# A change to a kernel

A Trainium2 kernel in raw Bass for eight cores. Each change is traced through the code before it is run; then its result is given, and at the end why.

## The inputs

From the reference program:

~~~python
kernel_name = 'mk_macaron_d1_jaxref_2048_02b817'
def setup_inputs(seed: int = 0):
    np.random.seed(seed)
    _w = jnp.asarray
    def _L0_attn_setup():
        import jax, jax.numpy as jnp
        import numpy as np
        HIDDEN = 2048
        NUM_HEADS = 16
        HEAD_DIM = 128
        WINDOW = 1024
        ROPE_THETA = 10000.0
        B, L = (1, 4096)
        def _apply_rotary(x, cos, sin):
            d2 = x.shape[-1] // 2
            x1, x2 = (x[..., :d2], x[..., d2:])
            return jnp.concatenate([x1 * cos - x2 * sin, x2 * cos + x1 * sin], axis=-1)
        key = jax.random.key(seed)
        k0, k1, k2, k3, k4 = jax.random.split(key, 5)
        s = 1.0 / np.sqrt(HIDDEN)
        return {'hidden_states': jax.random.normal(k0, (B, L, HIDDEN), dtype=jnp.float32), 'wq': jax.random.normal(k1, (HIDDEN, NUM_HEADS * HEAD_DIM), dtype=jnp.float32) * s, 'wk': jax.random.normal(k2, (HIDDEN, NUM_HEADS * HEAD_DIM), dtype=jnp.float32) * s, 'wv': jax.random.normal(k3, (HIDDEN, NUM_HEADS * HEAD_DIM), dtype=jnp.float32) * s, 'wo': jax.random.normal(k4, (NUM_HEADS * HEAD_DIM, HIDDEN), dtype=jnp.float32) * s}
    _L0_attn_in = _L0_attn_setup()
    def _L0_ffn_setup():
        import jax, jax.numpy as jnp
        import numpy as np
        TOP_K = 2
        SCALING = 32.0 / 16.0
        key = jax.random.key(seed)
        k1, k2, k3, k4 = jax.random.split(key, 4)
        B, S, D = (4, 2048, 2048)
        E, R = (8, 16)
        x = jax.random.normal(k1, (B, S, D), dtype=jnp.float32)
        gate_w = jax.random.normal(k2, (E, D), dtype=jnp.float32) * 0.02
        lora_A = jax.random.normal(k3, (E, R, D), dtype=jnp.float32) * 0.02
        lora_B = jax.random.normal(k4, (E, D, R), dtype=jnp.float32) * 0.02
        return {'x': x, 'gate_w': gate_w, 'lora_A': lora_A, 'lora_B': lora_B}
    _L0_ffn_in = _L0_ffn_setup()
    _d = {
        "L0_attn_hidden_states": _L0_attn_in["hidden_states"],
        "L0_attn_wq": _L0_attn_in["wq"],
        "L0_attn_wk": _L0_attn_in["wk"],
        "L0_attn_wv": _L0_attn_in["wv"],
        "L0_attn_wo": _L0_attn_in["wo"],
        "L0_ffn_gate_w": _L0_ffn_in["gate_w"],
        "L0_ffn_lora_A": _L0_ffn_in["lora_A"],
        "L0_ffn_lora_B": _L0_ffn_in["lora_B"],
    }
    _x0 = _d["L0_attn_hidden_states"]
    _d["L0_attn_hidden_states"] = jax.random.normal(jax.random.fold_in(jax.random.key(seed), 1), (4, 4096, 2048), dtype=_x0.dtype)
    del _x0
    return _d
~~~

## The kernel

This version passes the check below. Parts that the changes do not touch are left out, as marked.

~~~python
import numpy as np
import ml_dtypes
import concourse.bass as bass
import concourse.mybir as mybir
from concourse.bass_utils import run_bass_kernel_spmd
from concourse.bass import AP
from collections import namedtuple
from contextlib import ExitStack
F32 = mybir.dt.float32
BF16 = mybir.dt.bfloat16
U8 = mybir.dt.uint8
U32 = mybir.dt.uint32
# ... lines 13 to 15 left out
BSZ, SEQ, D = 4, 4096, 2048
# ... lines 17 to 42 left out
def _host_prepare(x, wq, wk, wv, wo, gate_w, lora_A, lora_B):
    r_, c_ = np.arange(128)[:, None], np.arange(128)[None, :]
    gA = np.ascontiguousarray(
        np.concatenate([np.asarray(gate_w).T.astype(np.float32, copy=False),
                        np.asarray(lora_A).reshape(ER, D).T.astype(np.float32, copy=False)],
                       axis=1).reshape(NCH, 128, GAW).transpose(1, 0, 2).reshape(128, NCH * GAW))
    bstack = np.ascontiguousarray(
        np.asarray(lora_B).transpose(0, 2, 1).reshape(ER, D).astype(np.float32, copy=False))
    shared = dict(wq=np.asarray(wq, np.float32), wk=np.asarray(wk, np.float32),
                  wv=np.asarray(wv, np.float32), wo=np.asarray(wo, np.float32),
                  gA=gA, bstack=bstack, ident=bf(np.eye(128)),
                  m_c=bf(np.where(c_ <= r_, 0.0, NEG)),
                  m_sel=(c_ > r_).astype(np.uint8),
                  m_wt=bf(r_ > c_), m_ct=bf(r_ <= c_))
    x = np.asarray(x, np.float32)
    in_maps = []
    for b in range(BSZ):
        for r in range(2):
            R = ROLES[r]
            t0 = FIRST[r] - R.OFF
            xe = np.zeros((MAXT, 128, D), np.float32)
            xe[0:R.NT] = x[b, t0 * 128:(t0 + R.NT) * 128].reshape(R.NT, 128, D)
            c2, s2 = _rope_tables(t0 * 128 + np.arange(MAXT * 128))
            in_maps.append(dict(shared, x_ext=xe, c2=c2, s2=s2,
                                role=np.array([[r]], np.uint32)))
    return in_maps
SEMS = (
    "ld_id", "ld_cst", "ld_tmp", "eps", "ld_tab", "ld_ga", "ld_bs", "ld_x0", "ld_x1", "ld_x2", "ld_x3", "ld_x4",
    "ld_s0", "ld_s1", "ld_s2", "ld_s3", "cast_w", "ld_wv3", "ld_wq0", "ld_wq1", "ld_wq2",
    "cast_qa", "cast_qd", "cast_o", "ld_wo0", "ld_wo1", "ld_wo2", "ld_wo3",
    "ld_un0", "ld_un1", "ld_u0", "ld_u1", "ld_c0", "ld_c1", "ld_qs0", "ld_qs1", "ld_os0", "ld_os1",
    "ld_k0", "ld_k1", "ld_k2", "ld_k3", "ld_v0", "ld_v1", "ld_v2", "ld_v3",
    "st_k0", "st_k1", "st_k2", "st_v0", "st_v1", "st_v2", "st_v3",
    "st_c", "st_un0", "st_un1", "st_un2", "st_un3", "st_un4",
    "st_q0", "st_q1", "st_o0", "st_o1", "st_y0", "st_y1",
    "x_mm", "x_ev", "t_xn", "t_un", "t_k0", "t_k1", "t_k2", "t_q0", "t_q1", "t_q2", "t_q3",
# ... lines 79 to 85 stand in the diff
)
Sems = namedtuple("Sems", SEMS)
class Kern:
    def __init__(self, nc, ctx):
        self.nc = nc
        dt = lambda n, s, d, k: nc.dram_tensor(n, s, d, kind=k).ap()
        self.roled = dt("role", [1, 1], U32, "ExternalInput")
        self.xd = dt("x_ext", [MAXT, 128, D], F32, "ExternalInput")
        self.wqd = dt("wq", [D, D], F32, "ExternalInput")
        self.wkd = dt("wk", [D, D], F32, "ExternalInput")
        self.wvd = dt("wv", [D, D], F32, "ExternalInput")
        self.wod = dt("wo", [D, D], F32, "ExternalInput")
        self.gAd = dt("gA", [128, NCH * GAW], F32, "ExternalInput")
        self.bsd = dt("bstack", [ER, D], F32, "ExternalInput")
        self.c2d = dt("c2", [128, MAXT * 64], F32, "ExternalInput")
        self.s2d = dt("s2", [128, MAXT * 64], F32, "ExternalInput")
        self.idd = dt("ident", [128, 128], BF16, "ExternalInput")
        self.mcd = dt("m_c", [128, 128], BF16, "ExternalInput")
        self.seld = dt("m_sel", [128, 128], U8, "ExternalInput")
        self.mwtd = dt("m_wt", [128, 128], BF16, "ExternalInput")
        self.mctd = dt("m_ct", [128, 128], BF16, "ExternalInput")
        self.yd = dt("y", [MAXQ, 128, D], F32, "ExternalOutput")
        self.kTd = dt("kT_s", [MAXT, 128, D], BF16, "Internal")
        self.vs = dt("v_s", [MAXT, 128, D], BF16, "Internal")
        self.cTd = dt("cT_s", [MAXQ, 128, ER], BF16, "Internal")
        self.unTs = dt("unT_s", [MAXQ, 128, D], BF16, "Internal")
# ... lines 112 to 123 left out
        self.s2_sb = tab[:, MAXT * 64:2 * MAXT * 64]
        self.cu = [tab[:, 2048 + 128 * j:2176 + 128 * j] for j in range(2)]
        self.uq = [tab[:, 1024 * j:1024 * j + 1024].bitcast(F32) for j in range(2)]
        self.gA_sb = sb("gA_sb", [128, NCH * GAW], BF16)
        self.bs_sb = sb("bs_sb", [128, D], BF16)
        self.w1 = sb("w1", [128, NCH * D], BF16)
        self.w2 = sb("w2", [128, NCH * D], BF16)
        self.xu = two("xu", [128, D], F32)
        wk = sb("work", [128, 24064], BF16)
        v = lambda a, n: wk[:, a:a + n]
        self.unT = [v(2048 * j, 2048) for j in range(G)]
        self.xn = [v(10240 + 2048 * j, 2048) for j in range(2)]
        self.xnT = v(14336, 2048)
        self.k_sb = [v(16384 + 512 * j, 512) for j in range(4)]
        self.rt_a = [v(18432 + 1024 * j, 512) for j in range(2)]
        self.rt_b = [v(18944 + 1024 * j, 512) for j in range(2)]
        self.v_sb = [v(20480 + 512 * j, 512) for j in range(4)]
        self.kT = [v(22528 + 512 * j, 512) for j in range(3)]
        self.xw = [self.w2[:, 4096 * j:4096 * j + 4096].bitcast(F32) for j in range(1, 4)]
        self.stage = [self.w2[:, 16384 + 4096 * j:20480 + 4096 * j].bitcast(F32) for j in range(4)]
        self.pT = [v(PTW * j, PTW) for j in range(PTB)]
        self.p = [v(20480, 1024), v(21504, 1024), v(6912, 1024)]
        self.p += [self.xu[1][:, 512 * j:512 * j + 512].bitcast(BF16) for j in range(2)]
        self.xk = [self.xu[0][:, 512 * j:512 * j + 512].bitcast(BF16) for j in range(2)]
        self.xv = [self.xu[0][:, 1024 + 512 * j:1536 + 512 * j].bitcast(BF16) for j in range(2)]
        self.wqs = [self.xu[0][:], self.xu[1][:], v(12288, 4096).bitcast(F32)]
# ... lines 150 to 155 stand in the diff
        self.q_sb = [v(16384 + 512 * j, 512) for j in range(4)]
        self.x3 = v(16384, 2048)
        self.x3T = v(18432, 2048)
        self.o_sb = [v(22528 + 512 * j, 512) for j in range(3)]
        self.eps = sb("eps_sb", [128, 1], F32)
        self.stat = two("stat", [128, 24], F32)
        self.mv = two("mv", [128, 2], F32)
        self.lnv = two("lnv", [128, 1], F32)
        self.warm = sb("warm", [128, 1], F32)
        self.rstd = two("rstd", [128, 1], F32)
        self.nmr = sb("nmr", [128, 1], F32)
        self.top = sb("top", [128, 8], F32)
        self.nt0 = sb("nt0", [128, 1], F32)
        self.gden = sb("gden", [128, 1], F32)
        self.grd = sb("grd", [128, 1], F32)
        self.p8 = sb("p8", [128, 8], F32)
        self.pm8 = sb("pm8", [128, 8], F32)
        self.g_sb = sb("g_sb", [128, GAW], F32)
        self.ch = sb("ch", [128, ER], BF16)
        self.chT = sb("chT", [128, 128], BF16)
        self.nm = sb("nm", [128, 4], F32)
        self.sums = sb("sums", [128, 16], F32)
        self.rcp = sb("rcp", [128, 16], F32)
        self.ps = ctx.enter_context(nc.psum_tensor("ps_all", [128, 4096], F32))
        self.S = Sems(*[ctx.enter_context(nc.semaphore(n)) for n in SEMS])
        S = self.S
# ... lines 182 to 195 left out
        self.st_y = (S.st_y0, S.st_y1)
# ... lines 197 to 205 left out
    def x(self, f):
        return self.xw[f - 2] if 2 <= f < G else self.xu[f % 2][:]
# ... lines 208 to 254 left out
    return [u[0:1], u[1:2], u[2:3], u[3:4]] if d >= 2 else [[], u[0:1], u[1:2], []]
def v_unit(R, t, qd):
    if t < G:
        return 4 * G + qd * G + t
    if t < R.NT - 4:
        return 8 * t + 4 + qd
    return 8 * (R.NT - 4) + 16 + 4 * qd + (t - (R.NT - 4))
def v_order(R, t, qd):
    if t < G:
        return qd * G + t
    if t < R.NT - 4:
        return 4 * t + qd
    return 4 * (R.NT - 4) + 4 * qd + (t - (R.NT - 4))
def kv_bank(r):
    return r % 3 if r < 4 * G else r % 6
def count(n, d, k):
    return len(range(d, n, k))
def tx(f):
    return 2 * f - 1 if f else 0
def tu(f):
    return 2 * f + 2 if f < G - 1 else 2 * G - 1
def ln1(f):
    return 2 * f if f else 1
def ln2(R, f):
    return 2 * f + 3 if f < R.NT - 1 else 2 * R.NT
def masked(R, a):
# ... lines 281 to 286 stand in the diff
    full = e >= 8
    kv = list(range(e - 7, e + 1)) if full else list(range(0, e + 1))
    return ph, e, kv, full
def last_use(R, m):
    ph, t = divmod(m, R.NT)
    return ph * R.NQ + min(t + 8, R.NT - 1) - R.OFF
def tp_slots(R):
    return range(8 * (R.NQ - 1), 8 * (R.NQ + 1) + 4)
def two_banks(R, n):
    return len(tile_of(R, n // 8)[2]) > 4
def tp_wide(R, k):
    return len([n for n in tp_slots(R)[:k] if two_banks(R, n)])
def p_slot(K, R, n):
    tp = tp_slots(R)
    if n < tp[0]:
        return K.p[n % 5], K.t_p[n % 5], n // 5
    if n in tp:
        return K.p[(n - tp[0]) % 3], None, None
    k = n - tp[-1] - 1
    return K.p[k % 3], K.t_r[k % 3], k // 3
def p_free(e, K, R, n):
    tp = tp_slots(R)
    _, sem, k = p_slot(K, R, n)
    if n in tp:
        j = n - tp[0]
        if j < 3:
# ... lines 313 to 336 left out
def pe_gate(e, K, F, bank, xnT):
    S = K.S
# ... lines 339 to 341 left out
    i.then_inc(S.g_mm, 1)
def pe_c(e, K, F, bank):
    S = K.S
# ... lines 345 to 351 left out
    S = K.S
# ... lines 353 to 360 left out
def pe_t(e, K, n, src, ln):
    S = K.S
    e.wait_ge(S.ln_ap, ln)
# ... lines 364 to 376 left out
    S = K.S
# ... lines 378 to 384 left out
    S = K.S
# ... lines 386 to 410 left out
    S = K.S
# ... lines 412 to 481 left out
    S = K.S
# ... lines 483 to 497 left out
def region(K, n):
    return K.ps[:, (n % 2) * 1024:(n % 2) * 1024 + 1024]
def pe_scores(e, K, R, a, h):
    S = K.S
# ... lines 502 to 522 left out
    if j >= 0 and h in (1, 2):
        e.wait_ge(S.x3_ev, 2 * j + h)
# ... lines 525 to 551 left out
    S = K.S
# ... lines 553 to 577 left out
    S = K.S
# ... lines 579 to 599 left out
    S = K.S
# ... lines 601 to 616 left out
            if h in (5, 7):
                pe_av(e, K, R, a, h // 2 - 2)
def pe_o(e, K, R, i, qd, c0, c1):
    S = K.S
    g, quad = 4 * i + qd, 2 * (R.NQ + i)
    if c0 == 0:
        e.wait_ge(K.ld_wo[qd], 64)
        if g < 2:
            p_evicted(e, K, R, len(tp_slots(R)))
        if g >= 2:
            e.wait_ge(S.o_add, g - 1)
        if g >= 9:
            e.wait_ge(S.y_add, 4 * R.NT + g - 8)
    if c0 == 0 and qd == 0:
        e.wait_ge(K.ld_os[i % 2], 16 * (i // 2 + 1))
        o_left(e, K, quad)
    for c in range(c0, c1):
        if c == 12 and qd == 0:
            o_left(e, K, quad + 1)
        m = e.matmul(K.bank(5 + g % 2), K.oT[i % 2][:, c * 128:(c + 1) * 128],
                     K.w(K.w1, qd, c), start=(c == 0), stop=False)
    if c1 == NCH:
        if qd == 0:
            e.wait_ge(K.ld_c[i % 2], 16 * (i // 2 + 1))
        e.matmul(K.bank(5 + g % 2), K.cu[i % 2], K.bs_sb[:, qd * 512:(qd + 1) * 512],
                 start=False, stop=True).then_inc(S.o_mm, 1)
# ... lines 643 to 648 stand in the diff
                     K.x3[:, (8 * x + c) * 128:(8 * x + c + 1) * 128], K.id_sb[:],
                     start=True, stop=True)
    m.then_inc(S.x3_mm, 1)
# ... lines 652 to 658 stand in the diff
                     K.gA_sb[:, c * GAW:(c + 1) * GAW], start=(c == 0), stop=(c == NCH - 1))
    i.then_inc(S.g_mm, 1)
def pe_c_b(e, K, R, j, n):
    S = K.S
    region_free(e, K, R, n)
    e.wait_ge(S.g_ch, R.NT + j + 1)
    e.matmul(region(K, n + 1)[:, 0:128], K.ch[:], K.id_sb[:],
             start=True, stop=True).then_inc(S.c_mm, 1)
def pe_y_b(e, K, R, j, s):
    S = K.S
    n = 4 * j + s
    if s == 0:
        e.wait_ge(S.c_ev, R.NT + j + 1)
    e.wait_ge(S.o_add, min(n + 8, 4 * R.NQ))
    if n >= 2:
        e.wait_ge(S.y_add, 4 * R.NT + n - 1)
    pe_y(e, K, s, 6 - s % 2)
def pe_phase_b2(e, K, R):
    S = K.S
    for i in range(R.NQ + 4):
        a = R.NQ + i
        att = i < R.NQ
        o2, o1 = 0 <= i - 2 < R.NQ, 0 <= i - 1 < R.NQ
        y4, f3 = 0 <= i - 4 < R.NQ, 0 <= i - 3 < R.NQ
        for h in range(8):
            n = 8 * a + h
            if att:
                pe_scores(e, K, R, a, h)
            pe_p(e, K, R, n - 2)
            c0, c1, c2 = (9, 11, 16) if h % 2 else (0, 2, 9)
            if h < 6 and o2:
                pe_o(e, K, R, i - 2, 1 + h // 2, c0, c1)
            if f3 and h < 2:
# ... lines 692 to 698 stand in the diff
            if h == 6 and o1:
                pe_o(e, K, R, i - 1, 0, 0, 4)
            if h == 6 and f3:
                pe_c_b(e, K, R, i - 3, n)
            if h == 6 and o1:
                pe_o(e, K, R, i - 1, 0, 4, 10)
            if h == 7 and o1:
# ... lines 706 to 711 stand in the diff
                pe_av(e, K, R, a, h // 2 - 2)
def dve_bn(e, K, L, xu, q):
    e.bn_stats(K.stat[L % 2][:, 6 * q:6 * q + 6],
               xu[:, q * 512:(q + 1) * 512]).then_inc(K.S.ln_st, 1)
def dve_aggr(e, K, L):
    S = K.S
    e.wait_ge(S.ln_st, 4 * L + 4)
    e.bn_aggr(K.mv[L % 2][:], K.stat[L % 2][:]).then_inc(S.ln_var, 1)
def dve_apply(e, K, L, xu, out):
    dve_aggr(e, K, L)
    e.wait_ge(K.S.ln_rstd, L + 1)
    e.tensor_scalar(out, xu, K.mv[L % 2][:, 0:1], K.rstd[L % 2][:, 0:1],
                    ALU.subtract, ALU.mult).then_inc(K.S.ln_ap, 1)
def dve_ln1(e, K, f):
    S = K.S
    K.x_landed(e, f)
    for q in range(4):
        dve_bn(e, K, ln1(f) - 1, K.x(f), q)
    if 1 <= f <= G:
        e.wait_ge(S.x_mm, 4 * tx(f - 1) + 4)
    elif f > G:
        e.wait_ge(S.t_xn, 16 * (f - G))
    dve_apply(e, K, ln1(f) - 1, K.x(f), K.xn[0])
def dve_ln2(e, K, R, f):
    S = K.S
    if 1 <= f <= G:
# ... lines 738 to 741 left out
def dve_top(e, K, own, lg):
    own.inc(e.max(K.top[:], lg))
    own.last(e)
    e.tensor_single_scalar(K.nt0[:], K.top[:, 0:1], -1.0, ALU.mult).then_inc(K.S.g_top, 1)
def dve_gates(e, K, own, F, lg, hh):
    S = K.S
    e.wait_ge(S.g_ex, F + 1)
    own.inc(e.scalar_tensor_tensor(K.pm8[:], lg, K.top[:, 1:2], K.p8[:], ALU.is_ge, ALU.mult,
                                   accum_out=K.gden[:, 0:1]))
    own.last(e)
    own.inc(e.reciprocal(K.grd[:], K.gden[:]))
    own.last(e)
    if F >= 1:
        e.wait_ge(S.c_mm, F)
    c8 = K.pm8[:]
    cbc = AP(c8.tensor, c8.offset, [list(c8.ap[0]), [1, 8], [0, 16]])
    e.scalar_tensor_tensor(K.ch[:].rearrange("p (x r) -> p x r", x=8),
                           hh.rearrange("p (x r) -> p x r", x=8), K.grd[:, 0:1], cbc,
                           ALU.mult, ALU.mult).then_inc(S.g_ch, 1)
def dve_gates_a(e, K, own, f):
    e.wait_ge(K.S.g_mm, f + 1)
    dve_top(e, K, own, K.bank(6, 0, 8))
    dve_gates(e, K, own, f, K.bank(6, 0, 8), K.bank(6, 8, GAW))
def dve_y(e, K, R, f, s):
    S = K.S
    e.wait_ge(S.y_mm, 4 * f + s + 1)
    x = K.x(f)[:, s * 512:(s + 1) * 512]
    e.tensor_add(x, x, K.bank(7 - s % 2)).then_inc(S.y_add, 1)
    e.wait_ge(S.y_add, 4 * f + s + 1)
    dve_bn(e, K, ln2(R, f) - 1, K.x(f), s)
def dve_y_out(e, K, R, j, s):
# ... lines 773 to 781 stand in the diff
    off = t * 64
    csl, ssl = K.c2_sb[:, off:off + 64], K.s2_sb[:, off:off + 64]
    cbc = AP(csl.tensor, csl.offset, [list(csl.ap[0]), [0, 4], [0, 2], [1, 64]])
    sbc = AP(ssl.tensor, ssl.offset, [list(ssl.ap[0]), [0, 4], [0, 2], [1, 64]])
    rot = AP(src.tensor, src.offset + 64, [list(src.ap[0]), [128, 4], [-64, 2], [1, 64]])
    x4 = lambda v: v.rearrange("p (h x j) -> p h x j", h=4, x=2)
    half = lambda v, x: AP(v.tensor, v.offset + 64 * x, [list(v.ap[0]), [128, 4], [1, 64]])
    ta, tb = K.rt_a[r % 2], K.rt_b[r % 2]
    e.tensor_tensor(x4(ta), x4(src), cbc, ALU.mult).then_inc(S.rope_t, 1)
    e.tensor_tensor(x4(tb), rot, sbc, ALU.mult).then_inc(S.rope_t, 1)
    e.wait_ge(S.rope_t, 3 * r + 2)
    e.tensor_tensor(half(src, 0), half(ta, 0), half(tb, 0), ALU.add).then_inc(S.rope_t, 1)
    e.tensor_tensor(half(src, 1), half(ta, 1), half(tb, 1), ALU.subtract).then_inc(S.rope, 1)
def dve_rope_k(e, K, R, t, qd):
    e.wait_ge(K.S.ld_tab, 32)
    e.wait_ge(K.S.kv_ev, k_unit(R, t, qd) + 1)
    r = k_order(t, qd)
    dve_rope(e, K, r, t, K.k_sb[r % 4])
def dve_front(e, K, R, own, f):
    dve_gates_a(e, K, own, f)
    dve_ln1(e, K, f + 1)
    for s in range(4):
        dve_y(e, K, R, f, s)
    dve_ln2(e, K, R, f)
WQBUF = (0, 1, 2, 0, 1, 2, 0, 1, 2, 0, 1, 0, 1, 0, 1, 0)
def wq_before(j):
    same = [i for i in range(j) if WQBUF[i] == WQBUF[j]]
    return same[-1] if same else None
def cast_wq(e, K, R, j):
    qd, g = divmod(j, 4)
# ... lines 812 to 869 left out
    S = K.S
# ... lines 871 to 882 left out
    S = K.S
# ... lines 884 to 887 left out
    S = K.S
# ... lines 889 to 907 left out
                dve_rcp(e, K, 2 * a - 1)
            if h == 7:
                dve_rcp(e, K, 2 * a)
def dve_o(e, K, R, i, qd):
    S = K.S
    g = 4 * i + qd
    if i < 2 and qd == 0:
        for sem in K.cast_q:
            e.wait_ge(sem, 8)
    if i == 1 and qd == 0:
        for j in (3, 4):
            e.wait_ge(K.t_p[j], 16 * count(tp_slots(R)[0], j, 5))
    if i >= 2:
        e.wait_ge(S.y_add, 4 * R.NT + g - 7)
    e.wait_ge(S.o_mm, g + 1)
    e.wait_ge(K.ld_u[g % 2], 16 * (g // 2 + 1))
    xu = K.xu[i % 2]
    e.tensor_add(xu[:, qd * 512:(qd + 1) * 512], K.uq[g % 2],
                 K.bank(5 + g % 2)).then_inc(S.o_add, 1)
    e.wait_ge(S.o_add, g + 1)
    dve_bn(e, K, 2 * R.NT + i, xu, qd)
def dve_ln3(e, K, R, j):
    S = K.S
    L = 2 * R.NT + j
    e.wait_ge(S.ln_st, 4 * L + 4)
    e.bn_aggr(K.mv[L % 2][:], K.stat[L % 2][:]).then_inc(S.ln_ag, 1)
# ... lines 934 to 939 stand in the diff
        a = R.NQ + i
        att = i < R.NQ
        o2 = 0 <= i - 2 < R.NQ
        y4, f3 = 0 <= i - 4 < R.NQ, 0 <= i - 3 < R.NQ
        for h in range(8):
            if att:
                dve_max(e, K, R, a, h)
            dve_p(e, K, R, 8 * a + h - 2)
            if h % 2 == 0 and o2:
                dve_o(e, K, R, i - 2, h // 2)
            if h == 6 and o2:
                dve_ln3(e, K, R, i - 2)
            if h == 3 and i <= R.NQ:
# ... lines 953 to 960 stand in the diff
            if h == 5 and f3:
# ... lines 962 to 967 stand in the diff
    e.activation(K.lnv[L % 2][:], K.mv[L % 2][:, 1:2], AF.Ln,
                 bias=K.eps[:, 0:1]).then_inc(S.ln_as, 1)
    e.wait_ge(S.ln_as, L + 1)
    e.activation(K.rstd[L % 2][:], K.lnv[L % 2][:, 0:1], AF.Exp,
                 scale=-0.5).then_inc(S.ln_rstd, 1)
def act_gex(e, K, F, lg):
    S = K.S
    e.wait_ge(S.g_top, F + 1)
    if F >= 1:
        e.wait_ge(S.g_ch, F)
    e.activation(K.p8[:], lg, AF.Exp, bias=K.nt0[:, 0:1]).then_inc(S.g_ex, 1)
def act_c(e, K, R, F, src):
    S = K.S
    e.wait_ge(S.c_mm, F + 1)
    if F >= 1:
        e.wait_ge(S.y_mm, 4 * F)
    if min(F, R.NT) > R.OFF:
        e.wait_ge(S.st_c, 16 * (min(F, R.NT) - R.OFF))
    e.activation(K.chT[:], src, AF.Copy).then_inc(S.c_ev, 1)
def act_k(e, K, R, t, qd):
    S = K.S
    r, o = k_unit(R, t, qd), k_order(t, qd)
    if o >= 4:
        e.wait_ge(K.t_k[(o - 4) % 3], 16 * ((o - 4) // 3 + 1))
    e.wait_ge(S.kv_mm, r + 1)
    e.activation(K.k_sb[o % 4], K.bank(kv_bank(r)), AF.Copy).then_inc(S.kv_ev, 1)
def act_v(e, K, R, t, qd):
    S = K.S
# ... lines 996 to 1004 left out
def load_piece(e, K, j):
    wd = K.wkd if j < 16 else K.wvd
    qd, g = divmod(j % 16, 4)
    e.dma_start(out=K.stage[stage_slot(j)].rearrange("p (c w) -> p c w", c=4),
                in_=wd[g * 512:(g + 1) * 512, qd * 512:(qd + 1) * 512].rearrange(
                    "(c p) w -> p c w", p=128)).then_inc(K.ld_s[stage_slot(j)], 16)
def act_cast(e, K, R, j0, j1):
    S = K.S
    for j in range(j0, j1):
        w = K.w1 if j < 16 else K.w2
        qd, g = divmod(j % 16, 4)
        e.wait_ge(K.ld_s[stage_slot(j)], 16 * stage_count(j))
        if 18 <= j < 24:
            e.wait_ge(S.ln_ap, ln2(R, 2 + (j - 18) // 2))
        e.activation(w[:, qd * 8192 + g * 2048:qd * 8192 + g * 2048 + 2048],
                     K.stage[stage_slot(j)], AF.Copy).then_inc(S.cast_w, 1)
        nxt = j + 4 if j < 20 else (j + 2 if 22 <= j < 26 else None)
        if nxt is not None:
            e.wait_ge(S.cast_w, j + 1)
            load_piece(e, K, nxt)
def act_t(e, K, n, out):
    S = K.S
    for q in range(4):
        e.wait_ge(S.x_mm, 4 * n + q + 1)
        e.activation(out[:, q * 512:(q + 1) * 512], K.bank(3 + (4 * n + q) % 3),
                     AF.Copy).then_inc(S.x_ev, 1)
def act_tx(e, K, f):
# ... lines 1032 to 1041 stand in the diff
    act_gex(e, K, 0, K.bank(6, 0, 8))
    act_c(e, K, R, 0, K.bank(6, 256, 384))
    act_tx(e, K, 1)
    act_cast(e, K, R, 0, 1)
    act_rstd(e, K, ln2(R, 0) - 1)
    act_gex(e, K, 1, K.bank(6, 0, 8))
    act_cast(e, K, R, 1, 2)
    for d in range(G):
        f, (u, v, w, z), j = d + 1, places(d), 4 * d + 2
        for t, qd in u:
            act_k(e, K, R, t, qd)
        if f < G:
            act_c(e, K, R, f, K.bank(6, 256, 384))
            act_rstd(e, K, ln1(f + 1) - 1)
        act_cast(e, K, R, j, j + 1)
        act_t(e, K, tu(d), K.unT[d])
        act_cast(e, K, R, j + 1, j + 2)
        for t, qd in v:
            act_k(e, K, R, t, qd)
        if f + 1 < G:
            act_tx(e, K, f + 1)
        act_cast(e, K, R, j + 2, j + 3)
        if f < G:
            act_rstd(e, K, ln2(R, f) - 1)
        for t, qd in w:
            act_k(e, K, R, t, qd)
# ... lines 1068 to 1115 left out
    S = K.S
# ... lines 1117 to 1124 left out
def act_exp(e, K, R, a, h):
    S = K.S
# ... lines 1127 to 1131 left out
    e.activation(p[:, 0:w], K.ps[:, (n % 2) * 1024:(n % 2) * 1024 + w], AF.Exp,
                 bias=K.nm[:, n % 4:n % 4 + 1],
# ... lines 1134 to 1138 left out
    S = K.S
# ... lines 1140 to 1146 left out
    S = K.S
# ... lines 1148 to 1160 left out
        e.wait_ge(K.st_v[d], 16 * R.NT)
    for k in range(4):
        act_q(e, K, R, 0, k)
    for a in range(R.NQ):
        q = a + 1 < R.NQ
        for h in range(8):
            act_p(e, K, R, 8 * a + h - 2)
            act_exp(e, K, R, a, h)
            if h % 2 == 1 and q:
                act_q(e, K, R, a + 1, h // 2)
            if h == 3 and a >= 1:
                act_av(e, K, R, 2 * a - 1)
            if h == 7:
                act_av(e, K, R, 2 * a)
def act_nm3(e, K, R, j):
    S = K.S
    L = 2 * R.NT + j
    act_rstd(e, K, L)
    e.wait_ge(S.ln_rstd, L + 1)
    if j >= 1:
        e.wait_ge(S.x3_ap, j)
    e.activation(K.nmr[:], K.mv[L % 2][:, 0:1], AF.Copy,
                 scale=K.rstd[L % 2][:, 0:1]).then_inc(S.ln_nm, 1)
def act_ln3(e, K, R, j):
    S = K.S
    L = 2 * R.NT + j
# ... lines 1187 to 1193 stand in the diff
    e.wait_ge(S.x3_mm, 2 * j + x + 1)
    if j >= 1:
        e.wait_ge(S.g_mm, R.NT + j)
    e.activation(K.x3T[:, x * 1024:(x + 1) * 1024], region(K, n + 1), AF.Copy).then_inc(S.x3_ev, 1)
def act_phase_b2(e, K, R):
    S = K.S
    for i in range(R.NQ + 3):
        a = R.NQ + i
        att = i < R.NQ
        o2 = 0 <= i - 2 < R.NQ
# ... lines 1204 to 1210 stand in the diff
                if i >= 4:
                    e.wait_ge(S.g_ch, R.NT + i - 3)
                e.activation(K.g_sb[:], region(K, n + 1)[:, 0:GAW], AF.Copy).then_inc(S.g_cp, 1)
            if h == 6 and f3:
                act_c(e, K, R, R.NT + i - 3, region(K, n + 1)[:, 0:128])
            act_p(e, K, R, n - 2)
            if att:
                act_exp(e, K, R, a, h)
            if h == 3 and i <= R.NQ:
                act_av(e, K, R, 2 * a - 1)
            if h == 4 and f3:
                act_gex(e, K, R.NT + i - 3, K.g_sb[:, 0:8])
            if h == 6 and o2:
                act_nm3(e, K, R, i - 2)
                act_ln3(e, K, R, i - 2)
            if h == 7 and att:
                act_av(e, K, R, 2 * a)
def cast_piece(e, K, j):
    qd, g = divmod(j, 4)
    e.dma_start(out=K.wob[qd][:, g * 4:(g + 1) * 4, :],
                in_=K.wod[g * 512:(g + 1) * 512, qd * 512:(qd + 1) * 512].rearrange(
                    "(c p) w -> p c w", p=128)).then_inc(K.S.cast_o, 16)
def load_wv3(e, K, g):
    o = 3 * 8192 + g * 2048
    e.dma_start(out=K.w2[:, o:o + 2048].rearrange("p (c w) -> p c w", c=4),
                in_=K.wvd[g * 512:(g + 1) * 512, 1536:2048].rearrange("(c p) w -> p c w", p=128)
                ).then_inc(K.S.ld_wv3, 16)
def load_wo(e, K, R, n):
    j, x = divmod(n, 4)
    if n == 0:
        e.wait_ge(K.S.cast_o, 256)
    if x == 0:
        e.wait_ge(K.S.q_mm, 4 * (R.NQ - 1) + j + 1)
    o = j * 8192 + x * 2048
    e.dma_start(out=K.w1[:, o:o + 2048].rearrange("p (c w) -> p c w", c=4),
                in_=K.wob[j][:, x * 4:(x + 1) * 4, :]).then_inc(K.ld_wo[j], 16)
def pool_st_k(e, K, t, qd):
    o = k_order(t, qd)
    e.wait_ge(K.t_k[o % 3], 16 * (o // 3 + 1))
    e.dma_start(out=K.kTd[t][:, qd * 512:(qd + 1) * 512], in_=K.kT[o % 3]).then_inc(K.st_k[o % 3], 16)
def pool_st_v(e, K, R, t, qd):
    o = v_order(R, t, qd)
    e.wait_ge(K.S.kv_ev, v_unit(R, t, qd) + 1)
    e.dma_start(out=K.vs[t][:, qd * 512:(qd + 1) * 512], in_=K.v_sb[o % 4]).then_inc(K.st_v[o % 4], 16)
def pool_st_c(e, K, R, f):
    if f >= R.OFF:
        e.wait_ge(K.S.c_ev, f + 1)
        e.dma_start(out=K.cTd[f - R.OFF], in_=K.chT[:]).then_inc(K.S.st_c, 16)
def pool_st_un(e, K, R, f):
    if f >= R.OFF:
        if f < G:
            e.wait_ge(K.S.x_ev, 4 * tu(f) + 4)
# ... lines 1263 to 1273 stand in the diff
    e.dma_start(out=K.s2_sb, in_=K.s2d[:]).then_inc(S.ld_tab, 16)
    for d in range(G):
        u = stage_units(d)
        if d + 1 < G:
            pool_st_c(e, K, R, d + 1)
        pool_st_un(e, K, R, d)
        for t, qd in u:
            pool_st_k(e, K, t, qd)
    for d in range(G, G + 3):
        for t, qd in stage_units(d):
            pool_st_k(e, K, t, qd)
    e.wait_ge(S.cast_w, 28)
    for g in range(4):
        load_wv3(e, K, g)
    for qd in range(4):
        f = G + qd // 2
        for t in range(G):
            if qd % 2 == 0 and t == 2:
                pool_st_c(e, K, R, f)
            pool_st_v(e, K, R, t, qd)
            if qd % 2 == 1 and t == 2:
                pool_st_un(e, K, R, f)
    j = 0
    for t in range(G, R.NT):
        f = t + 2
        pool_st_k(e, K, t, 0)
# ... lines 1300 to 1331 left out
def pool_k_load(e, K, R, m):
    S = K.S
    ph, t = divmod(m, R.NT)
# ... lines 1335 to 1346 left out
def pool_v_load(e, K, R, m):
    S = K.S
    ph, t = divmod(m, R.NT)
# ... lines 1350 to 1364 left out
def pool_mask(e, K, R, n):
    S = K.S
    a, h = divmod(n, 8)
    ph, et, kv, full = tile_of(R, a)
    p_landed(e, K, R, n)
    if full:
        pT = K.pT[n % PTB]
        e.tensor_tensor(pT[:, 1024:1152], pT[:, 896:1024], K.mwt_sb[:], ALU.mult).then_inc(S.pm, 1)
        e.tensor_tensor(pT[:, 896:1024], pT[:, 896:1024], K.mct_sb[:], ALU.mult).then_inc(S.pm, 1)
# ... lines 1374 to 1377 left out
def pool_st_o(e, K, quad):
    o_left(e, K, quad)
    i, j = divmod(quad, 2)
    e.dma_start(out=K.oTd[i][:, j * 512:(j + 1) * 512], in_=K.o1T[j]).then_inc(K.st_o[j], 16)
def pool_qT(e, K, R, i):
    S = K.S
# ... lines 1384 to 1404 left out
    S = K.S
# ... lines 1406 to 1412 left out
    S = K.S
    e.wait_ge(S.ld_cst, 64)
    plan = ring_loads(R)
    for a in range(R.NQ):
        for h in range(8):
            if 8 * a + h >= 2:
                pool_mask(e, K, R, 8 * a + h - 2)
            if h == 0 and a >= 2:
                pool_st_o(e, K, 2 * a - 3)
            if h == 1 and a == R.NQ - 1:
                pool_qT(e, K, R, 0)
            if h == 2:
                for m in plan[a]:
                    pool_k_load(e, K, R, m)
                pool_st_q(e, K, a, 2)
            if h == 4:
                for m in plan[a]:
                    pool_v_load(e, K, R, m)
                pool_st_q(e, K, a, 3)
            if h == 5 and a >= 1:
                pool_st_o(e, K, 2 * a - 2)
            if a == R.NQ - 2 and h == 7:
                pool_tmp(e, K, R)
            if a == R.NQ - 2 and h in (3, 5, 7):
                load_wo(e, K, R, h // 2 - 1)
            if a == R.NQ - 1 and h < 6:
                load_wo(e, K, R, 3 + h)
# ... lines 1440 to 1446 stand in the diff
        e.wait_ge(S.o_mm, 4 * (i - 1))
    if i == 0:
        e.wait_ge(S.q_mm, 4 * R.NQ)
    e.wait_ge(S.st_o0, 16 * (i + 1))
    e.wait_ge(S.st_o1, 16 * (i + 1))
    e.dma_start(out=K.oT[i % 2][:, 0:1024], in_=K.oTd[i]).then_inc(K.ld_os[i % 2], 16)
def pool_phase_b2(e, K, R):
    S = K.S
    plan = ring_loads(R)
    for i in range(R.NQ + 4):
        a = R.NQ + i
        att = i < R.NQ
        for h in range(8):
            if 8 * a + h - 2 < 16 * R.NQ:
                pool_mask(e, K, R, 8 * a + h - 2)
            if h == 0 and i == 0:
                pool_st_o(e, K, 2 * R.NQ - 3)
            if h == 0 and i == 1:
                pool_st_o(e, K, 2 * R.NQ - 1)
            if h == 1 and i + 1 < R.NQ:
                pool_qT(e, K, R, i + 1)
            if h == 2 and att:
                for m in plan[a]:
                    pool_k_load(e, K, R, m)
            if h == 4 and att:
                for m in plan[a]:
                    pool_v_load(e, K, R, m)
            if h == 5 and i == 0:
                pool_st_o(e, K, 2 * R.NQ - 2)
            if i == 0 and h < 6:
                load_wo(e, K, R, 9 + h)
            if i == 1 and h == 0:
                load_wo(e, K, R, 15)
            if h == 1 and i == 1:
# ... lines 1481 to 1490 stand in the diff
    e.dma_start_transpose(out=out.rearrange("p (c q) -> p c q", c=nb), in_=in_).then_inc(sem, 16)
def sp_k(e, K, t, qd):
    o = k_order(t, qd)
    e.wait_ge(K.S.rope, o + 1)
    if o >= 3:
        e.wait_ge(K.st_k[o % 3], 16 * (o // 3))
    sp_t(e, K.kT[o % 3], K.k_sb[o % 4], 4, K.t_k[o % 3])
def sp_xn(e, K, f):
    S = K.S
    e.wait_ge(S.ln_ap, ln1(f))
    if f >= 1:
        e.wait_ge(S.g_mm, f)
    sp_t(e, K.xnT, K.xn[0], NCH, S.t_xn)
def sp_x(e, K, R, f):
    if f < 2:
        e.wait_ge(K.S.ln_ap, ln2(R, f))
        e.dma_start(out=K.xu[f][:], in_=K.xd[6 - f]).then_inc(K.ld_x[f], 16)
    elif f + 2 < R.NT:
        e.wait_ge(K.S.ln_ap, ln2(R, f))
        e.dma_start(out=K.x(f), in_=K.xd[f + 2]).then_inc(K.ld_x[f % 2], 16)
def sp_xw(e, K, f):
    e.dma_start(out=K.x(f), in_=K.xd[f]).then_inc(K.ld_xw[f - 2], 16)
def sp_un(e, K, R, f):
    S = K.S
    sp_x(e, K, R, f)
    e.wait_ge(S.ln_ap, ln2(R, f))
    e.wait_ge(S.kv_mm, v_unit(R, f - G, 3) + 1)
# ... lines 1518 to 1528 stand in the diff
    for j in range(1, 4):
        load_piece(e, K, j)
    e.wait_ge(S.ld_s3, 16)
    sp_xw(e, K, 3)
    for dst, src in ((K.mc_sb, K.mcd), (K.sel_sb, K.seld),
                     (K.mwt_sb, K.mwtd), (K.mct_sb, K.mctd)):
        e.dma_start(out=dst[:], in_=src[:]).then_inc(S.ld_cst, 16)
    e.wait_ge(S.cast_w, 4)
    sp_xw(e, K, 4)
    for d in range(G):
        if d == 4:
            sp_xn(e, K, G)
        for t, qd in stage_units(d):
            sp_k(e, K, t, qd)
        if d == 0:
            sp_x(e, K, R, 1)
        if d == 2:
            sp_x(e, K, R, 0)
    for d in range(G, G + 3):
        for t, qd in stage_units(d):
            sp_k(e, K, t, qd)
    for f in (G, G + 1):
        sp_xn(e, K, f + 1)
        sp_un(e, K, R, f)
    for t in range(G, R.NT):
        f = t + 2
        if f + 1 < R.NT:
            sp_xn(e, K, f + 1)
        for qd in range(4):
            sp_k(e, K, t, qd)
        if f < R.NT:
            sp_un(e, K, R, f)
        if f == R.NT - 1:
            sp_wq(e, K, R, 0)
            sp_wq(e, K, R, 1)
def sp_wq(e, K, R, j):
    S = K.S
# ... lines 1566 to 1568 left out
    elif b < 2:
        e.wait_ge(S.ln_ap, 2 * R.NT)
    else:
        e.wait_ge(S.t_xn, 16 * (R.NT - G))
        e.wait_ge(S.t_un, 16 * (R.NT - G))
        e.wait_ge(S.g_mm, R.NT)
    qd, g = divmod(j, 4)
# ... lines 1576 to 1579 left out
    S = K.S
# ... lines 1581 to 1589 left out
    S = K.S
# ... lines 1591 to 1600 left out
    S = K.S
# ... lines 1602 to 1611 left out
    S = K.S
# ... lines 1613 to 1617 left out
    S = K.S
# ... lines 1619 to 1627 left out
    S = K.S
# ... lines 1629 to 1649 left out
    S = K.S
# ... lines 1651 to 1658 left out
    S = K.S
# ... lines 1660 to 1666 left out
    S = K.S
# ... lines 1668 to 1690 left out
        program(ROLES[0])
    with e.Else():
        program(ROLES[1])
def build():
    nc = bass.Bass("TRN2", target_bir_lowering=False)
    with ExitStack() as ctx:
        K = Kern(nc, ctx)
        blk = ctx.enter_context(nc.Block())
        @blk.tensor
        def _(e):
            def program(R):
                pe_phase_a(e, K, R)
                pe_phase_b1(e, K, R)
                pe_phase_b2(e, K, R)
            each_role(e, K, program)
        @blk.vector
        def _(e):
            def program(R):
                own = Count(K.S.g_dv)
                dve_phase_a(e, K, R, own)
                dve_phase_b1(e, K, R)
                dve_phase_b2(e, K, R, own)
            each_role(e, K, program)
        @blk.scalar
        def _(e):
            def program(R):
# ... lines 1717 to 1722 stand in the diff
            def program(R):
# ... lines 1724 to 1729 stand in the diff
            def program(R):
# ... lines 1731 to 1736 stand in the diff
           L0_attn_wo, L0_ffn_gate_w, L0_ffn_lora_A, L0_ffn_lora_B):
    x = np.asarray(L0_attn_hidden_states, np.float32)
    in_maps = _host_prepare(x, L0_attn_wq, L0_attn_wk, L0_attn_wv, L0_attn_wo,
                            L0_ffn_gate_w, L0_ffn_lora_A, L0_ffn_lora_B)
    nc = build()
    res = run_bass_kernel_spmd(nc, in_maps, core_ids=list(range(8)))
    out = np.empty((BSZ, SEQ, D), np.float32)
    for c in range(8):
        b, row0, n = own_rows(c)
        y = np.asarray(res.results[c]["y"], np.float32).reshape(MAXQ * 128, D)
        out[b, row0:row0 + n, :] = y[0:n]
    return out
~~~

## The check

Each version is built for the chip and then run in the instruction-level simulator with its race detector on. The run must end, and the outputs must be finite and agree with the reference within bounds. A version can fail by a data race, a semaphore race, a deadlock, NaN or inf, wrong values, a read of memory that it has not written, or a refusal by the build. The simulator fills memory that was never written with NaN and refuses most reads of bytes that still belong to an earlier tile.

## Change 1, to the kernel above

~~~diff
--- before.py
+++ after.py
@@ -79,7 +79,7 @@
     "t_p0", "t_p1", "t_p2", "t_p3", "t_p4", "t_r0", "t_r1", "t_r2",
     "o_t0", "o_t1", "o_t2",
     "p_mm5", "p_mm6", "p_ev5", "p_ev6",
-    "ln_st", "ln_ag", "ln_var", "ln_as", "ln_rstd", "ln_nm", "ln_ap", "x3_ap", "x3_mm", "x3_ev",
+    "ln_st", "ln_ag", "ln_var", "ln_as", "ln_rstd", "ln_nm", "ln_ap", "x3_ap", "x3_mm", "x3_ev", "x3_apd", "x3_evd",
     "g_mm", "g_cp", "g_dv", "g_top", "g_ex", "g_pm", "g_ch", "c_mm", "c_ev", "y_mm", "y_add",
     "kv_mm", "kv_ev", "rope_t", "rope", "q_mm", "q_ev", "o_mm", "o_add",
     "s_mm", "a_sel", "a_max", "a_exp", "pm", "a_rcp", "av_mm", "av_ev", "av_t",
@@ -150,6 +150,7 @@
         self.q2T = [v(7936 + 512 * j, 512) for j in range(2)]
         self.o1T = [v(8960 + 512 * j, 512) for j in range(2)]
         self.ys = [v(7936 + 1024 * j, 1024).bitcast(F32) for j in range(2)]
+        self.yl = self.ys + [v(20480 + 1024 * j, 1024).bitcast(F32) for j in range(2)]
         self.unTB = [v(10240 + 2048 * j, 2048) for j in range(2)]
         self.oT = self.unTB
         self.qT = [v(14336 + 1024 * j, 1024) for j in range(2)]
@@ -281,6 +282,13 @@
     b1 = max(0, min(a, R.NQ) - max(0, 8 - R.OFF))
     b2 = max(0, a - R.NQ - max(0, 8 - R.OFF))
     return 8 * (b1 + b2)
+def y_place(K, R, n):
+    j, s = divmod(n, 4)
+    if j < R.NQ - 2:
+        return K.ys[s % 2], n // 2
+    if j == R.NQ - 2:
+        return K.yl[s], n // 2 if s < 2 else 0
+    return K.yl[s], n // 2 - 1
 def tile_of(R, a):
     ph, i = divmod(a, R.NQ)
     e = i + R.OFF
@@ -643,6 +651,8 @@
 def pe_x3(e, K, R, j, x, n):
     S = K.S
     e.wait_ge(S.x3_ap, j + 1)
+    if j == R.NQ - 1 and x == 1:
+        e.wait_ge(S.x3_apd, 1)
     region_free(e, K, R, n)
     for c in range(8):
         m = e.matmul(region(K, n + 1)[:, c * 128:(c + 1) * 128],
@@ -652,7 +662,11 @@
 def pe_gate_b(e, K, R, j, n):
     S = K.S
     region_free(e, K, R, n)
-    e.wait_ge(S.x3_ev, 2 * j + 2)
+    if j < R.NQ - 1:
+        e.wait_ge(S.x3_ev, 2 * j + 2)
+    else:
+        e.wait_ge(S.x3_ev, 2 * j + 1)
+        e.wait_ge(S.x3_evd, 1)
     out = region(K, n + 1)[:, 0:GAW]
     for c in range(NCH):
         i = e.matmul(out, K.x3T[:, c * 128:(c + 1) * 128],
@@ -692,7 +706,7 @@
                 pe_x3(e, K, R, i - 3, h, n)
             if f3 and h == 2:
                 pe_gate_b(e, K, R, i - 3, n)
-            if y4 and h in (1, 3, 5):
+            if y4 and h in (1, 3, 5) and i != R.NQ + 2:
                 pe_y_b(e, K, R, i - 4, h // 2 + 1)
             if h < 6 and o2:
                 pe_o(e, K, R, i - 2, 1 + h // 2, c1, c2)
@@ -706,6 +720,9 @@
                 pe_o(e, K, R, i - 1, 0, 10, 16)
             if h == 7 and f3:
                 pe_y_b(e, K, R, i - 3, 0)
+            if h == 7 and i == R.NQ + 1:
+                for s in range(1, 4):
+                    pe_y_b(e, K, R, R.NQ - 2, s)
             if h in (1, 3) and i <= R.NQ:
                 pe_av(e, K, R, a - 1, h // 2 + 2)
             if h in (5, 7) and att:
@@ -773,9 +790,10 @@
     S = K.S
     F, n = R.NT + j, 4 * j + s
     e.wait_ge(S.y_mm, 4 * F + s + 1)
-    if n >= 2:
-        e.wait_ge(K.st_y[n % 2], 16 * (n // 2))
-    e.tensor_add(K.ys[n % 2], K.xu[j % 2][:, s * 512:(s + 1) * 512],
+    out, before = y_place(K, R, n)
+    if before:
+        e.wait_ge(K.st_y[n % 2], 16 * before)
+    e.tensor_add(out, K.xu[j % 2][:, s * 512:(s + 1) * 512],
                  K.bank(6 - s % 2)).then_inc(S.y_add, 1)
 def dve_rope(e, K, r, t, src):
     S = K.S
@@ -934,6 +952,20 @@
     e.wait_ge(S.ln_ag, j + 1)
     e.tensor_single_scalar(K.mv[L % 2][:, 0:1], K.mv[L % 2][:, 0:1], -1.0,
                            ALU.mult).then_inc(S.ln_var, 1)
+def dve_ln3_last(e, K, R):
+    S = K.S
+    j = R.NQ - 1
+    L = 2 * R.NT + j
+    e.wait_ge(S.ln_nm, j + 1)
+    e.wait_ge(S.x3_mm, 2 * j)
+    e.tensor_scalar(K.x3[:, 1024:2048], K.xu[j % 2][:, 1024:2048], K.rstd[L % 2][:, 0:1],
+                    K.nmr[:, 0:1], ALU.mult, ALU.add).then_inc(S.x3_apd, 1)
+def dve_x3_last(e, K, R, n):
+    S = K.S
+    j = R.NQ - 1
+    e.wait_ge(S.x3_mm, 2 * j + 2)
+    e.wait_ge(S.g_mm, R.NT + j)
+    e.tensor_copy(K.x3T[:, 1024:2048], region(K, n + 1)).then_inc(S.x3_evd, 1)
 def dve_phase_b2(e, K, R, own):
     S = K.S
     for i in range(R.NQ + 4):
@@ -953,8 +985,10 @@
                 dve_rcp(e, K, 2 * a - 1)
             if h == 7 and att:
                 dve_rcp(e, K, 2 * a)
-            if h in (1, 3, 5) and y4:
+            if h in (1, 3, 5) and y4 and i != R.NQ + 2:
                 dve_y_out(e, K, R, i - 4, h // 2 + 1)
+            if h == 1 and i == R.NQ + 2:
+                dve_x3_last(e, K, R, 8 * a + h)
             if h == 3 and f3:
                 e.wait_ge(S.g_cp, i - 2)
                 dve_top(e, K, own, K.g_sb[:, 0:8])
@@ -962,6 +996,10 @@
                 dve_gates(e, K, own, R.NT + i - 3, K.g_sb[:, 0:8], K.g_sb[:, 8:GAW])
             if h == 7 and f3:
                 dve_y_out(e, K, R, i - 3, 0)
+            if h == 7 and i == R.NQ + 1:
+                dve_ln3_last(e, K, R)
+                for s in range(1, 4):
+                    dve_y_out(e, K, R, R.NQ - 2, s)
 def act_rstd(e, K, L):
     S = K.S
     e.wait_ge(S.ln_var, L + 1)
@@ -1032,10 +1070,11 @@
     if f >= 1:
         e.wait_ge(K.S.g_mm, f)
     act_t(e, K, tx(f), K.xnT)
+def act_first(e, K):
+    e.wait_ge(K.S.eps, 1)
+    e.activation(K.warm[:], K.eps[:], AF.Exp)
 def act_phase_a(e, K, R):
     S = K.S
-    e.wait_ge(S.eps, 1)
-    e.activation(K.warm[:], K.eps[:], AF.Exp)
     act_rstd(e, K, 0)
     act_tx(e, K, 0)
     act_rstd(e, K, 1)
@@ -1187,7 +1226,8 @@
     e.wait_ge(S.ln_nm, j + 1)
     if j >= 1:
         e.wait_ge(S.x3_mm, 2 * j)
-    e.activation(K.x3, K.xu[j % 2][:], AF.Identity, bias=K.nmr[:, 0:1],
+    w = D if j < R.NQ - 1 else 1024
+    e.activation(K.x3[:, 0:w], K.xu[j % 2][:, 0:w], AF.Identity, bias=K.nmr[:, 0:1],
                  scale=K.rstd[L % 2][:, 0:1]).then_inc(S.x3_ap, 1)
 def act_x3(e, K, R, j, x, n):
     S = K.S
@@ -1204,7 +1244,7 @@
         f3 = 0 <= i - 3 < R.NQ
         for h in range(8):
             n = 8 * a + h
-            if h < 2 and f3:
+            if f3 and (h == 0 or h == 1 and i - 3 < R.NQ - 1):
                 act_x3(e, K, R, i - 3, h, n)
             if h == 2 and f3:
                 e.wait_ge(S.g_mm, R.NT + i - 2)
@@ -1263,11 +1303,13 @@
         else:
             e.wait_ge(K.S.t_un, 16 * (f - G + 1))
         e.dma_start(out=K.unTs[f - R.OFF], in_=K.unT[f % G]).then_inc(K.st_un[f % G], 16)
-def pool_phase_a(e, K, R):
+def pool_first(e, K):
     S = K.S
     e.memset(K.eps[:], 1e-5).then_inc(S.eps, 1)
     e.dma_start(out=K.gA_sb[:], in_=K.gAd[:]).then_inc(S.ld_ga, 16)
     e.dma_start(out=K.bs_sb[:], in_=K.bsd[:]).then_inc(S.ld_bs, 16)
+def pool_phase_a(e, K, R):
+    S = K.S
     pool_st_c(e, K, R, 0)
     e.wait_ge(S.c_ev, 1)
     e.dma_start(out=K.c2_sb, in_=K.c2d[:]).then_inc(S.ld_tab, 16)
@@ -1440,7 +1482,7 @@
 def pool_st_y(e, K, R, i, s):
     n = 4 * i + s
     e.wait_ge(K.S.y_add, 4 * (R.NT + i) + s + 1)
-    e.dma_start(out=K.yd[i][:, s * 512:(s + 1) * 512], in_=K.ys[n % 2]).then_inc(K.st_y[n % 2], 16)
+    e.dma_start(out=K.yd[i][:, s * 512:(s + 1) * 512], in_=y_place(K, R, n)[0]).then_inc(K.st_y[n % 2], 16)
 def pool_oT(e, K, R, i):
     S = K.S
     if i >= 2:
@@ -1481,10 +1523,11 @@
                 pool_oT(e, K, R, 0)
             if h == 7 and 1 <= i < R.NQ:
                 pool_oT(e, K, R, i)
-            if h == 0 and 0 <= i - 4 < R.NQ:
-                pool_st_y(e, K, R, i - 4, 0)
-            if h in (2, 4, 6) and 0 <= i - 4 < R.NQ:
+            if h % 2 == 0 and 0 <= i - 4 < R.NQ and i != R.NQ + 2:
                 pool_st_y(e, K, R, i - 4, h // 2)
+            if h == 7 and i == R.NQ + 1:
+                for s in range(4):
+                    pool_st_y(e, K, R, R.NQ - 2, s)
     for s in range(2):
         e.wait_ge(K.st_y[s], 32 * R.NQ)
 def sp_t(e, out, in_, nb, sem):
@@ -1518,11 +1561,13 @@
     if f - G >= R.OFF:
         e.wait_ge(K.st_un[f % G], 16 * len([j for j in range(R.OFF, f) if j % G == f % G]))
     sp_t(e, K.unT[f % G], K.xn[1], NCH, S.t_un)
-def sp_phase_a(e, K, R):
+def sp_first(e, K):
     S = K.S
     e.dma_start(out=K.xu[0][:], in_=K.xd[0]).then_inc(S.ld_x0, 16)
     e.dma_start(out=K.id_sb[:], in_=K.idd[:]).then_inc(S.ld_id, 16)
     e.dma_start(out=K.xu[1][:], in_=K.xd[1]).then_inc(S.ld_x1, 16)
+def sp_phase_a(e, K, R):
+    S = K.S
     e.wait_ge(S.ld_x0, 16)
     load_piece(e, K, 0)
     sp_xw(e, K, 2)
@@ -1717,6 +1762,7 @@
                 act_phase_a(e, K, R)
                 act_phase_b1(e, K, R)
                 act_phase_b2(e, K, R)
+            act_first(e, K)
             each_role(e, K, program)
         @blk.gpsimd
         def _(e):
@@ -1724,6 +1770,7 @@
                 pool_phase_a(e, K, R)
                 pool_phase_b1(e, K, R)
                 pool_phase_b2(e, K, R)
+            pool_first(e, K)
             each_role(e, K, program)
         @blk.sync
         def _(e):
@@ -1731,6 +1778,7 @@
                 sp_phase_a(e, K, R)
                 sp_phase_b1(e, K, R)
                 sp_phase_b2(e, K, R)
+            sp_first(e, K)
             each_role(e, K, program)
     return nc
 def kernel(L0_attn_hidden_states, L0_attn_wq, L0_attn_wk, L0_attn_wv,
~~~

### Trace

1. The hunks, in order.
 - SEMS gains "x3_apd" and "x3_evd".
 - `self.yl` is `ys` plus two F32 views at work 20480 and 21504, which are also `p[0]` and `p[1]`.
 - `y_place` gives the buffer and prior-store count for output piece n.
 - `pe_x3` gets a wait on x3_apd for the last tile's x=1. `pe_gate_b` splits its wait into x3_ev and x3_evd.
 - `pe_phase_b2` moves pieces 1..3 of tile NQ-2 from i=NQ+2 to i=NQ+1, h=7 (PSUM banks 5 and 6).
 - `dve_y_out` uses `y_place`. `dve_ln3_last` and `dve_x3_last` are new. The DVE loop moves the same pieces.
 - Prologues `act_first`, `pool_first` and `sp_first` move ahead of the role branch.
 - `act_ln3` narrows to 1024 columns for the last tile, and `act_x3` skips h=1 there.
 - `pool_st_y` takes its source from `y_place`. The Pool loop issues four stores of tile NQ-2 at i=NQ+1, h=7.

2. Prologues. Do eps, ld_x0 and the rest keep their producers? Pool still does `memset(K.eps[:]...).then_inc(S.eps, 1)`, and ACT still waits `S.eps, 1` before the warm-up. SP's three loads keep their semaphores and order. Each is executed once, before either role's program. Closed.

3. Normalised last tile. ACT writes x3 columns 0..1023 and DVE writes 1024..2047. DVE waits `ln_nm >= NQ`, which ACT increments after rstd and nmr of this tile. It also waits `x3_mm >= 2(NQ-1)`, so both x3 reads of tile NQ-2 are finished. The xu data were finished before the statistics, through `o_add` and ln_st. PE waits `x3_ap >= NQ` at x=0 and x3_apd at x=1, and the x=1 matmuls read `K.x3` chunks 8..15, exactly the DVE half. The tensor_scalar computes x*rstd + nmr, the same form as the Identity activation. Closed by `e.wait_ge(S.x3_apd, 1)`.

4. x3T last half. At i=NQ+2, h=1, n+1 is even, so PE writes region 0 (banks 0-1), and DVE reads region 0 after `x3_mm >= 2j+2`. The x3T columns 1024..2047 were read by the previous gate; `g_mm >= NT+j` covers that. The gate at h=2 writes region 1 (banks 2-3), which ACT drained under `x3_ev >= 2j+1`. The gate also waits x3_evd before it reads the DVE half. A DVE PSUM read into bf16 SBUF is legal, with a single PSUM input. Does anyone need x3_ev = 2*NQ? The printed score wait `2*j+h` runs only with attention, long before the last tile. Closed, except that `region_free` is left out.

5. Can moving y pieces to h=7 of i=NQ+1 hang? PE waits `o_add >= min(n+8, 4NQ)`. For n=4(NQ-2)+s this is 4NQ, reached by `dve_o(NQ-1, 3)` at h=6 of that same i. DVE order is y piece 0, `dve_ln3_last`, pieces 1..3. `dve_ln3_last` needs ln_nm, which ACT gives at h=6 after DVE's `dve_ln3`, and x3_mm 2(NQ-1), which PE gave at h=0 and 1. PE piece 2 waits y_add through piece 0, and piece 3 waits for piece 1. No cycle appears. Banks 5 and 6 are free of projections because all of them were evacuated by o_add 4NQ. Closed.

6. The new buffers. `yl[2]` and `yl[3]` alias p[0] and p[1], with `before` = 0. Could a probability transpose still read them? The last slot is n=16NQ-1. Its consumers are the mask on Pool and then PE's AV work, which ends in i=NQ; PE's y matmuls of i=NQ+1 come later in PE order. DVE waits y_mm. MATMULs complete in program order by the Trainium skill's page on TensorE, so the chain reaches the transposes, provided the AV waits in left-out lines cover them. The printed `p_landed` in `pool_mask` supports this. Nothing in view contradicts it.

7. Output counts. Take NQ=16 as a sample; the formula is general. Tile 14 has n=56..59 and tile 15 has n=60..63. On st_y0, the stores are k=n//2 for even n.
 - n=56 (ys[0]) waits 16*28: 28 earlier stores (n=0,2,..54), all of them. Exact.
 - n=58 goes to yl[2] with no wait. Pool issues the stores of 56 and 58 with only y_add waits between them: `for s in range(4): pool_st_y(...)`. Both can be in flight, and both increment st_y0.
 - n=60 writes ys[0] again and waits 16*(30-1) = 464, meant as "store 56 is done". The semaphore was at 448, and stores 56 and 58 may add up to 32.

8. Does anything force store 56 to land before 58 starts adding? Both come from the gpsimd queue, but the skill's DMA page says that two DMAs in flight sharing one semaphore can fill each other's count, since each of 16 engines posts its own +1, and that DMAs on one queue are not completion-ordered. So 464 is reachable by, say, 8 increments of each, with ys[0] still being read. Before the change, `16 * (n // 2)` was waited by DVE before every write, so one store per semaphore was in flight. That guard is gone for n=58.

9. Is there another wait that saves it? Between those stores and DVE's n=60 (i=NQ+2, h=7), the printed chain goes through x3, gate, g_ch, c_mm, c_ev and y_mm. None of these waits on st_y. Pool's own st_y wait is only the final `32 * R.NQ`. So the two increments stay unordered with the 464 wait.

10. The same pattern repeats. n=61 waits 464 on st_y1 with 57 and 59 outstanding. n=62 writes yl[2] and waits 16*30 = 480, with store 60 possibly in flight since Pool issues it at i=NQ+3, h=0; if 58 lags, 60 can fill its count. Elsewhere the printed code gives one semaphore per slot (st_k0..2, st_v0..3, ld_s0..3), or waits for the full total (ld_cst 64, cast_o 256).

11. Weighing. Values and data arrival look right, and no deadlock was found. The fault is the partial-count wait on st_y0 and st_y1 for tile NQ-1, which the increments of two different stores can meet. The consequence is a possible overwrite of ys during its store, but the wait is the thing met first. The forecast is a semaphore race; a data race on ys is the lesser alternative.

Verdict before the run: it fails with a semaphore race (chance of passing: 12 in 100).

### Result

The version failed with a semaphore race.

~~~text
SemaphoreRace: DVE (I-26555) waits for semaphore $163 st_y0 >= 528, which can be met by Pool (I-37713) (incremented it to 528) and also by Pool (I-37717) (incremented it to 544): on hardware the wait may pass after either.
~~~

## Trying a fix

Steps 7, 8 and 10 found this. With NQ = 18, 528 is piece 68's wait for store 64. Pool's increments to 528 and 544 are stores 64 and 66. Pieces 68 and 69 must wait for both earlier stores; pieces 70 and 71 may keep `n // 2 - 1`.

~~~diff
--- before.py
+++ after.py
@@ -289,5 +289,5 @@
     if j == R.NQ - 2:
         return K.yl[s], n // 2 if s < 2 else 0
-    return K.yl[s], n // 2 - 1
+    return K.yl[s], n // 2 if s < 2 else n // 2 - 1
 def tile_of(R, a):
     ph, i = divmod(a, R.NQ)
~~~

Piece 68 now waits for 544 on st_y0, and piece 69 for 544 on st_y1: full totals of everything issued. Stores 68 and 69 follow those waits through y_add, so the 544 waits of pieces 70 and 71 cannot be filled early. Pool issues stores 64 to 67 beforehand, so no cycle appears. The remaining risk is a hidden race on `p[0]`, `p[1]` or in the left-out `region_free`. Chance of passing: 88 in 100.

The patched version passed the check.

The pass confirms that the wait for 544 is unambiguous and that the last two pieces may keep `n // 2 - 1`; it was not run on a chip. This is a cure. It gives up overlap: piece 68 reuses only the bytes of store 64, yet now waits for store 66 too. "Pieces 68 and 69 must wait for both earlier stores" holds only while the stores share `st_y0` and `st_y1`; separate semaphores for `K.yl[2]` and `K.yl[3]`, with the counts and Pool's final waits rewritten to match, should also do, though that was not run. The feared hidden race did not appear.

## Why change 1 failed

A wait for at least a count proves that a particular store has landed only if no other increment can fill that count. By the Trainium skill's DMA page, DMAs in flight on one semaphore can fill each other's count, and one queue does not order completion. On a chip the reuse of `ys[0]` could overwrite bytes still being stored.

Before the change, `e.wait_ge(K.st_y[n % 2], 16 * (n // 2))` stood before every write from n = 2 on.

The trace in hindsight. Steps 7 and 8 decided it, with 9 ruling out another ordering. Their sample NQ = 16 gave a wait of 464 with two stores outstanding after 448; the reported role has NQ = 18.

Step 10's worry about the third piece of the last tile went with the same line: its predecessor's store is issued only after DVE has waited for the full total, so it cannot fill the later wait of the same value.

The pass also settles, for that check, the doubts resting on left-out lines: `region_free` in step 4 and the AV waits in step 6. Both stand unchanged in the patched version.

To carry over. When a change adds output buffers and lets more stores go out on an existing semaphore, list the stores in flight at each remaining wait. A count below their joint total does not show that a particular store has landed unless no other increment can fill that count.
